# A change to a kernel

A Trainium2 kernel in Tile. Each change is traced through the code before it is run; then its result is given, and at the end why.

## The inputs

From the reference program:

~~~python
kernel_name = 'mk_xattn_ffn_d2_seqx_r4_5add20'
~~~

The reference program's inputs, by name, type and shape:

~~~text
x: float32 [4, 512, 256]
ctx_1024: float32 [4, 512, 256]
L0_xattn_W_diff: float32 [256, 256]
L0_xattn_b_diff: float32 [256]
L0_xattn_ln_g: float32 [256]
L0_xattn_ln_b: float32 [256]
L0_xattn_W1: float32 [1024, 256]
L0_xattn_b1: float32 [1024]
L0_xattn_W2: float32 [256, 1024]
L0_xattn_b2: float32 [256]
L0_ffn_W_in: float32 [256, 256]
L0_ffn_b_in: float32 [256]
L0_ffn_W_gate: float32 [256, 8]
L0_ffn_b_gate: float32 [8]
L0_ffn_W1: float32 [8, 256, 1024]
L0_ffn_b1: float32 [8, 1024]
L0_ffn_W2: float32 [8, 1024, 256]
L0_ffn_b2: float32 [8, 256]
L0_ffn_W_out: float32 [256, 256]
L0_ffn_b_out: float32 [256]
L1_xattn_Wq: float32 [256, 256]
L1_xattn_bq: float32 [256]
L1_xattn_Wk: float32 [256, 256]
L1_xattn_bk: float32 [256]
L1_xattn_Wv: float32 [256, 256]
L1_xattn_bv: float32 [256]
L1_xattn_Wo: float32 [256, 256]
L1_xattn_bo: float32 [256]
L1_ffn_w_red: float32 [256, 16]
L1_ffn_wg: float32 [8, 16]
L1_ffn_W1: float32 [8, 256, 512]
L1_ffn_b1: float32 [8, 512]
L1_ffn_W2: float32 [8, 512, 256]
L1_ffn_b2: float32 [8, 256]
~~~

## The kernel

This version passes the check below. Parts that the changes do not touch are left out, as marked.

~~~python
from contextlib import ExitStack
from itertools import chain
import numpy as np
import concourse.bacc as bacc
import concourse.bass as bass
import concourse.tile as tile
from concourse import mybir
from concourse._compat import with_exitstack
from concourse.bass import ts
from concourse.bass_utils import run_bass_kernel_spmd
from concourse.masks import make_identity
F32 = mybir.dt.float32
AF = mybir.ActivationFunctionType
ALU = mybir.AluOpType
AX = mybir.AxisListType
I32 = mybir.dt.int32
B, S, D = 4, 512, 256
P = 128
NT = S // P
NC = D // P
HD = 1024
NE = 8
H1 = 512
HEADS, DH = 16, 16
NG = 4
RED = 16
LN_EPS = 1e-5
P_EPS = 1e-8
N = B * S
CAP = N
ROW = D + 1
TT = 256
TILES0 = (2 * N + NE * (TT - 1)) // TT
TILES1 = (N + NE * (TT - 1)) // TT
NOWHERE = 1 << 20
@with_exitstack
def xattn_ffn_kernel(ctx: ExitStack, tc: tile.TileContext, a: dict, out: bass.AP):
    nc = tc.nc
    const = ctx.enter_context(tc.tile_pool(name="const", bufs=1))
    wpool = ctx.enter_context(tc.tile_pool(name="weights", bufs=2))
# ... lines 41 to 46 stand in the diff
    def load_batch(b):
        xb = const.tile([P, NT, D], F32, tag=f"x{b}", name=f"x{b}")
        cb = cpool.tile([P, NT, D + 2], F32, tag=f"c{b}", name=f"c{b}")
        nc.sync.dma_start(xb, a["x"][b].rearrange("(p t) d -> p t d", t=NT))
        nc.sync.dma_start(cb[:, :, 0:D], a["ctx_1024"][b].rearrange("(p t) d -> p t d", t=NT))
        nc.gpsimd.memset(cb[:, :, D : D + 2], 1.0)
        xs.append(xb)
        cs.append(cb)
    load_batch(0)
    ident = const.tile([P, P], F32, tag="ident", name="ident")
    make_identity(nc, ident)
    halved = const.tile([P, NT], F32, tag="halved", name="halved")
    nc.gpsimd.memset(halved, -0.5)
    falling = const.tile([P, NT, NE], F32, tag="falling", name="falling")
    for e in range(NE):
        nc.gpsimd.memset(falling[:, :, e : e + 1], float(NE - e))
    def rows(name, n=D):
        w = const.tile([P, NC, n], F32, tag=name, name=name)
        nc.sync.dma_start(w, a[name].rearrange("(c p) n -> p c n", p=P))
        return w
    def columns(name):
        w = const.tile(list(a[name].shape), F32, tag=name, name=name)
        nc.sync.dma_start(w, a[name])
        return w
    def spread_row(name, n=D):
        w = const.tile([P, n], F32, tag=name, name=name)
        nc.sync.dma_start(w, a[name].partition_broadcast(P))
        return w
    def packed(name):
        padded = wpool.tile([P, NC, HEADS, 32], F32, tag="w1", name=f"{name}_in")
        w = const.tile([P, NC, HEADS, DH], F32, tag=name, name=name)
        nc.sync.dma_start(padded, a[name].rearrange("(c p) (h r) -> p c h r", p=P, r=32))
        for c in range(NC):
            nc.gpsimd.tensor_copy(w[:, c, :, :], padded[:, c, :, 1 : 1 + DH])
        return w.rearrange("p c h d -> p c (h d)")
    def packed_column(name):
        w = const.tile([P, NC], F32, tag=name, name=name)
        for hd in range(HEADS):
            c, r = divmod(hd * DH, P)
            g, j = divmod(hd, 4)
            nc.sync.dma_start(w[r : r + DH, c : c + 1], a[name][32 * j + 1 : 32 * j + 1 + DH, g : g + 1])
        return w
    def load_w1(ap, n):
        w = wpool.tile([P, NC, n], F32, tag="w1", name="w1")
        nc.sync.dma_start(w, ap.rearrange("(c p) n -> p c n", p=P))
        return w
    def load_w2(ap, n):
# ... lines 94 to 119 stand in the diff
        before, before, pattern=[[1, P]], compare_op=ALU.is_gt, fill=0.0, base=0, channel_multiplier=-1
    )
    ones = const.tile([P, P], F32, tag="ones", name="ones")
    nc.gpsimd.memset(ones, 1.0)
    region = const.tile([P, NT, NE], F32, tag="region", name="region")
    full = const.tile([P, NE, CAP // TT], F32, tag="full", name="full")
    number = const.tile([P, TILES0, NE], F32, tag="number", name="number")
# ... lines 127 to 139 left out
    PIECES = 16
    def clear(layer):
        n = (NE + 1) * CAP // PIECES
        for i in range(PIECES):
            piece = nc.sync.dma_start(
                sent[layer][i * n : (i + 1) * n, :].rearrange("(p r) w -> p r w", p=P),
                nowhere.unsqueeze(1).to_broadcast([P, n // P, ROW]),
            )
            tc.keep_in_program_order(piece)
# ... lines 149 to 171 stand in the diff
            ps = psT.tile([P, S], F32, tag="psT", name="psTr")
            for t in range(NT):
                nc.tensor.transpose(ps[:, ts(t, P)], src[:, t, ts(c, P)], ident)
            if finish is not None:
                finish(dst[:, c, :], ps, c)
            elif c % 2:
# ... lines 178 to 274 stand in the diff
            more = small.tile([P, NE, CAP // TT], F32, tag="more", name="more")
            nc.vector.tensor_tensor(more, over(n, CAP // TT), full, ALU.is_gt)
            count = small.tile([P, NE], F32, tag="count", name="count")
            nc.vector.tensor_reduce(count, more, AX.X, ALU.add)
            end = small.tile([P, NE], F32, tag="end", name="end")
            nc.vector.tensor_tensor_scan(end, ones[:, 0:NE], count, 0.0, ALU.mult, ALU.add)
            past = small.tile([P, TILES0, NE], F32, tag="past", name="past")
            e = small.tile([P, TILES0], F32, tag="e_of", name="e_of")
# ... lines 283 to 301 left out
        def tiles(self, n_tiles, usual, n, w1_all, w2_all, b1_all, b2_all, func, tp, midp, pm_pool, po_pool, also):
            def load(i):
                e = nc.sync.value_load(self.expert[0:1, i : i + 1], min_val=0, max_val=NE - 1)
                row = nc.sync.value_load(self.row[0:1, i : i + 1], min_val=0, max_val=NE * CAP)
                rows = tp.tile([P, TT // P, ROW], F32, tag="rows", name="rows")
# ... lines 307 to 315 left out
                ps = psT.tile([P, NC, TT // P, P], F32, tag="psT", name="psIn")
# ... lines 317 to 322 left out
            def give(rows, w2, b2, mid):
                y = tp.tile([P, TT // P, D], F32, tag="y", name="y")
                def take(u, po):
                    nc.vector.tensor_tensor(y[:, u, :], po, b2, ALU.add)
                    i = nc.gpsimd.indirect_dma_start(
                        out=came[self.layer][:, :],
                        out_offset=bass.IndirectOffsetOnAxis(ap=rows[:, u, D:ROW].bitcast(I32), axis=0),
                        in_=y[:, u, :],
                        in_offset=None,
                        bounds_check=came[self.layer].shape[0] - 1,
                        oob_is_err=False,
# ... lines 334 to 337 left out
            def run(first, last):
                rows, w1, w2, b1, b2 = load(first)
                inT = turn(rows)
                for i in range(first, last):
                    mid = hidden(w1, n, inT, b1, func, midp, pm_pool)
                    now = rows, w2, b2, mid
                    if i + 1 < last:
                        rows, w1, w2, b1, b2 = load(i + 1)
# ... lines 346 to 351 left out
    def hidden(w1, n, inT, bias, func, midp, psum):
        m = inT.shape[2]
        mid = midp.tile([P, n // P, m], F32, tag="mid", name="mid")
        for k in range(n // P):
            pm = psum.tile([P, m], F32, tag="pm", name="pm")
            for c in range(NC):
                nc.tensor.matmul(pm, w1[:, c, ts(k, P)], inT[:, c, :], start=c == 0, stop=c == NC - 1)
            if func == AF.Relu and k % 2:
                nc.vector.tensor_scalar(mid[:, k, :], pm, bias[:, k : k + 1], 0.0, ALU.add, ALU.max)
            else:
                nc.scalar.activation(mid[:, k, :], pm, func, bias=bias[:, k : k + 1])
        return mid
    def project(mid, w2, psum, use):
        n = mid.shape[1]
        for t in range(mid.shape[2] // P):
            po = psum.tile([P, D], F32, tag="po", name="po")
# ... lines 368 to 385 stand in the diff
    def negated(dst, ps, c):
        if c % 2:
            nc.scalar.mul(dst, ps, -1.0)
        else:
            nc.vector.tensor_scalar(dst, ps, -1.0, None, ALU.mult)
    def affine(dst, ps, c):
        nc.vector.tensor_scalar(dst, ps, ln_g_col[:, c : c + 1], ln_b_col[:, c : c + 1], ALU.mult, ALU.add)
    with tc.tile_pool(name="l0a", bufs=2) as lp, tc.tile_pool(name="l0tmp", bufs=2) as tp, tc.tile_pool(
        name="l0mid", bufs=1
# ... lines 395 to 423 stand in the diff
                pm = pm_pool.tile([P, S], F32, tag="pm", name="pm_sid")
                for c in range(NC):
                    nc.tensor.matmul(pm, lT[:, c, ts(m, P)], dT[:, c, :], start=c == 0, stop=c == NC - 1)
                nc.scalar.activation(es[:, m, :], pm, AF.Exp, scale=-1.0 / D**0.5)
                yield
            neg = tp.tile([P, NT, D], F32, tag="neg", name="neg", bufs=1)
            for t in range(NT):
                pf = po_pool.tile([P, D + 2], F32, tag="po", name="pf")
# ... lines 432 to 439 left out
            diffT = lp.tile([P, NC, S], F32, tag="lT", name="diffT")
# ... lines 441 to 443 left out
            for t in range(NT):
                pd = po_pool.tile([P, D], F32, tag="po", name="pd")
                for c in range(NC):
                    nc.tensor.matmul(pd, diffT[:, c, ts(t, P)], wdT[:, c, :], start=c == 0, stop=c == NC - 1)
                nc.vector.tensor_tensor(f[:, t, :], pd, q[:, t, :], ALU.add)
                yield
        def perceive(b):
            xb, f = xs[b], fs[b]
# ... lines 452 to 457 stand in the diff
            yield
            mid = midp.tile([P, HD // P, S], F32, tag="mid", name="mid")
            for k in range(HD // P):
                pm = pm_pool.tile([P, S], F32, tag="pm", name="pm")
                for c in range(NC):
# ... lines 463 to 468 stand in the diff
                    nc.tensor.matmul(
                        po, mid[:, k, ts(t, P)], w2_mlp[:, k, :], start=k == 0, stop=k == HD // P - 1
                    )
# ... lines 472 to 482 stand in the diff
            vc = wpool.tile([P, NT, D], F32, tag="w2", name="vc")
            cT, kc = kc[:, 0, :, :], kc[:, 1, :, :]
            for c in range(NC):
                ps = psT.tile([P, S], F32, tag="psT", name="psTr1")
                for t in range(NT):
                    nc.tensor.transpose(ps[:, ts(t, P)], cb[:, t, ts(c, P)], ident)
                nc.scalar.copy(cT[:, c, :], ps)
                yield
            for m in range(NC):
                ps = psT.tile([P, S], F32, tag="psT", name="pk")
                for c in range(NC):
                    nc.tensor.matmul(ps, wk[:, c, ts(m, P)], cT[:, c, :], start=c == 0, stop=c == NC - 1)
                nc.scalar.activation(kc[:, m, :], ps, AF.Identity, bias=bk[:, m : m + 1])
                yield
            nc.sync.dma_start(keys[b].rearrange("(m p) s -> p m s", p=P), kc)
            for t in range(0, NT, 2):
                pv = psT.tile([P, 2, D], F32, tag="psT", name="pv")
                for u in range(2):
                    for c in range(NC):
                        nc.tensor.matmul(
                            pv[:, u, :], cT[:, c, ts(t + u, P)], wv[:, c, :], start=c == 0, stop=c == NC - 1
                        )
                    yield
                nc.vector.tensor_tensor(
                    vc[:, t : t + 2, :], pv, bv.unsqueeze(1).to_broadcast([P, 2, D]), ALU.add
# ... lines 508 to 525 stand in the diff
    def places(pool):
        i = len(kTs)
        kT = pool.tile([P, NG, S], F32, tag=f"kT{i}", name=f"kT{i}")
        qT = pool.tile([P, NG, S], F32, tag=f"qT{i}", name=f"qT{i}")
        va = pool.tile([P, NT, HEADS, 32], F32, tag=f"va{i}", name=f"va{i}")
        kTs.append(kT)
        qTs.append(qT)
        vas.append(va)
# ... lines 534 to 540 left out
    def fetch(b):
        kT, va = kTs[b % 2], vas[b % 2]
        for hd in range(HEADS):
            g, r = divmod(hd, 4)
            tc.keep_in_program_order(
                nc.sync.dma_start(kT[32 * r + 1 : 32 * r + 1 + DH, g, :], keys[b][hd * DH : (hd + 1) * DH, :])
            )
            if r == 3:
                yield
        vc = heads.tile([P, NT, HEADS, DH], F32, tag="vc", name="vc1")
        tc.keep_in_program_order(nc.sync.dma_start(vc.rearrange("p t h d -> p (t h d)"), values[b]))
        yield
# ... lines 553 to 603 stand in the diff
            tp, midp, pm_pool, po_pool, early,
        )
        back = came[0].rearrange("(k b p t) d -> k b p t d", k=2, b=B, t=NT)
        for b in range(B):
            y1 = tp.tile([P, NT, D], F32, tag="xn", name="y1")
            y2 = tp.tile([P, NT, D], F32, tag="tT", name="y2")
            nc.sync.dma_start(y1, back[0, b])
            nc.sync.dma_start(y2, back[1, b])
            for t in range(NT):
                nc.vector.tensor_scalar(y1[:, t, :], y1[:, t, :], shares[b][:, 0, t : t + 1], None, ALU.mult)
                nc.vector.scalar_tensor_tensor(
                    y1[:, t, :], y2[:, t, :], shares[b][:, 1, t : t + 1], y1[:, t, :], ALU.mult, ALU.add
                )
            aT = xtp.tile([P, NC, S], F32, tag="xnT", name="aT")
            transposed(aT, y1)
            def add_x(t, po, xb=xs[b]):
                nc.vector.tensor_tensor(xb[:, t, :], po, xb[:, t, :], ALU.add)
# ... lines 621 to 627 stand in the diff
    ) as ps_pool:
        AHEAD = 2
# ... lines 630 to 639 stand in the diff
                for t in range(NT):
                    nc.tensor.transpose(ps[:, ts(t, P)], src[:, t, ts(c, P)], ident)
                nc.scalar.copy(dst[:, c, :], ps)
                yield
        def prepare(b):
            xb = xs[b]
            xn = sp.tile([P, NT, D], F32, tag="xn", name="xn1")
            xnT = xtp.tile([P, NC, S], F32, tag="xnT", name="xnT1")
# ... lines 648 to 652 left out
            for m in range(NC):
                ps = psT.tile([P, S], F32, tag="psT", name="pq")
# ... lines 655 to 658 left out
        def place(b):
# ... lines 660 to 665 left out
            for hd in range(HEADS):
                g, r = divmod(hd, 4)
                m, at = divmod(hd * DH, P)
# ... lines 669 to 698 left out
            pt = psT.tile([P, S], F32, tag="psT", name="pt")
# ... lines 700 to 712 left out
        def divide(i, avs):
            b, g = divmod(i, NG)
            if g == 0:
                ctxs[b] = lp.tile([P, NT, HEADS, DH], F32, tag="ctx", name="ctx")
            ps = psT.tile([P, NT, 4, 32], F32, tag="psT", name="psCtx")
# ... lines 718 to 727 left out
        def finish(b):
            xb = xs[b]
            cxT = xtp.tile([P, NC, S], F32, tag="xnT", name="cxT")
            yield from flipped(cxT, ctxs[b].rearrange("p t h d -> p t (h d)"), "psTr2")
            for t in range(0, NT, 2):
                po = psT.tile([P, 2, D], F32, tag="psT", name="po1")
                for u in range(2):
                    for c in range(NC):
                        nc.tensor.matmul(
                            po[:, u, :], cxT[:, c, ts(t + u, P)], wo[:, c, :], start=c == 0, stop=c == NC - 1
                        )
# ... lines 739 to 781 stand in the diff
            nc.gpsimd.memset(nms[i], 0.0)
        side = []
        exs = {}
        def step():
            while side and next(side[0], "end") == "end":
                side.pop(0)
        with tc.manual_schedule(engines={mybir.EngineType.PE}):
# ... lines 789 to 794 left out
            for i in range(-AHEAD, groups + 1):
                if (i + AHEAD) % NG == 0 and (i + AHEAD) // NG + 1 < B:
                    side.append(prepare((i + AHEAD) // NG + 1))
                for n in range(2 * NT):
# ... lines 799 to 807 left out
                            av = psT.tile([P, S], F32, tag="psT", name="av")
                        weigh(i, t, av)
                    if n == 0 and i >= 0 and i % NG == 0 and i // NG + 1 < B:
                        place(i // NG + 1)
                    if n == 1 and 0 <= i + 1 < groups:
                        put_greatest(i + 1)
                    elif n == 3 and i > 0:
                        divide(i - 1, avs)
                        if i % NG == 0:
                            side += [finish(i // NG - 1), choose(i // NG - 1)]
                    else:
                        step()
                    if n % 4 == 3 and 0 <= i:
                        next(clear1, None)
            while side:
                step()
    with tc.tile_pool(name="f1tmp", bufs=2) as tp, tc.tile_pool(
        name="f1mid", bufs=2
# ... lines 826 to 832 stand in the diff
        )
        back = came[1].rearrange("(b p t) d -> b p t d", b=B, t=NT)
        for b in range(B):
            y1 = tp.tile([P, NT, D], F32, tag="y1", name="y1")
            nc.sync.dma_start(y1, back[b])
# ... lines 838 to 885 left out
~~~

## The check

Each version is built for the chip and then run in the instruction-level simulator with its race detector on. The run must end, and the outputs must be finite and agree with the reference within bounds. A version can fail by a data race, a semaphore race, a deadlock, NaN or inf, wrong values, a read of memory that it has not written, or a refusal by the build. The simulator fills memory that was never written with NaN and refuses most reads of bytes that still belong to an earlier tile. Tile gives a tile its slot at its first write; tiles of one tag take their slots in the order in which the code first writes them, while other ready work may be reordered; a deadlock over slots is found when the kernel is built. The race detector takes semaphore waits and drains, with what follows from them, as order. Queue order serves between TensorE's matmuls and transposes, except in the row-tile case below; on another engine it does not order a compute instruction's write after an earlier compute instruction's read, whatever the distance. It also counts as data races, when nothing orders them, two engines on one PSUM bank and 32-partition quadrant, reads included; two matmuls from different row tiles of one tiling mode into one bank and quadrant; and two Pool instructions in which different Q7 cores both read or both write the same 16 partitions, the cores being counted from each operand's start partition. A wait on an engine's compute instruction covers its earlier compute instructions. Most reads of SBUF or PSUM bytes last written under another tensor's name are refused, padding included.

## Change 1, to the kernel above

~~~diff
--- before.py
+++ after.py
@@ -41,6 +41,7 @@
     small = ctx.enter_context(tc.tile_pool(name="small", bufs=3))
     xtp = ctx.enter_context(tc.tile_pool(name="xnT", bufs=2))
     psT = ctx.enter_context(tc.tile_pool(name="psT", bufs=2, space=bass.MemoryType.PSUM))
+    fp0 = ctx.enter_context(tc.tile_pool(name="f0", bufs=1))
     layer0 = ExitStack()
     cpool = layer0.enter_context(tc.tile_pool(name="context", bufs=1))
     xs, cs = [], []
@@ -94,26 +95,31 @@
         w = wpool.tile([P, n // P, D], F32, tag="w2", name="w2")
         nc.sync.dma_start(w, ap.rearrange("(k p) n -> p k n", p=P))
         return w
+    wk, wv = packed("Wk_pad"), rows("L1_xattn_Wv")
+    bk, bv = packed_column("bk_pad"), spread_row("L1_xattn_bv")
+    load_batch(1)
     wdT = rows("WdT")
     b_diff = spread_row("L0_xattn_b_diff")
-    load_batch(1)
     ln_g_col, ln_b_col = columns("ln_g_col"), columns("ln_b_col")
     w1_mlp, b1_mlp = load_w1(a["W1T"], HD), columns("b1_mlp_col")
     b2_mlp, w2_mlp = spread_row("L0_xattn_b2"), load_w2(a["W2T"], HD)
     ln_g, ln_b = spread_row("L0_xattn_ln_g"), spread_row("L0_xattn_ln_b")
-    wk, wv = packed("Wk_pad"), rows("L1_xattn_Wv")
-    bk, bv = packed_column("bk_pad"), spread_row("L1_xattn_bv")
+    w_in = const.tile([P, NC, D + NE], F32, tag="w_in", name="w_in")
+    nc.sync.dma_start(w_in[:, :, 0:D], a["L0_ffn_W_in"].rearrange("(c p) n -> p c n", p=P))
+    w_gate, b_in = rows("L0_ffn_W_gate", NE), columns("b_in_col")
+    b_gate = spread_row("L0_ffn_b_gate", NE)
     load_batch(2)
     load_batch(3)
-    w_in, w_gate, w_out = rows("L0_ffn_W_in"), rows("L0_ffn_W_gate", NE), rows("L0_ffn_W_out")
-    b_in, b_gate, b_out = columns("b_in_col"), spread_row("L0_ffn_b_gate", NE), spread_row("L0_ffn_b_out")
-    wq, bo = packed("Wq_pad"), spread_row("L1_xattn_bo")
-    bq = packed_column("bq_pad")
-    wo = const.tile([P, NC, D], F32, tag="wo", name="wo")
-    for hd in range(HEADS):
-        c, r = divmod(hd * DH, P)
-        nc.sync.dma_start(wo[r : r + DH, c, :], a["Wo_pad"][32 * hd + 1 : 32 * hd + 1 + DH, :])
-    w_red, wg = rows("L1_ffn_w_red", RED), columns("L1_ffn_wg")
+    def load_later():
+        w_out, b_out = rows("L0_ffn_W_out"), spread_row("L0_ffn_b_out")
+        wq, bo = packed("Wq_pad"), spread_row("L1_xattn_bo")
+        bq = packed_column("bq_pad")
+        wo = const.tile([P, NC, D], F32, tag="wo", name="wo")
+        for hd in range(HEADS):
+            c, r = divmod(hd * DH, P)
+            nc.sync.dma_start(wo[r : r + DH, c, :], a["Wo_pad"][32 * hd + 1 : 32 * hd + 1 + DH, :])
+        w_red, wg = rows("L1_ffn_w_red", RED), columns("L1_ffn_wg")
+        return w_out, b_out, wq, bo, bq, wo, w_red, wg
     before = const.tile([P, P], F32, tag="before", name="before")
     nc.gpsimd.memset(before, 1.0)
     nc.gpsimd.affine_select(
@@ -149,23 +155,27 @@
             yield
     keys = [tc.dram_tile([D, S], F32, name=f"keys{b}") for b in range(B)]
     values = [tc.dram_tile([P, NT * D], F32, name=f"values{b}") for b in range(B)]
+    def pad(n):
+        for _ in range(n):
+            yield
     def over(v, n):
         return v.unsqueeze(2).to_broadcast([P, v.shape[1], n])
-    def per_token(v):
-        return v.unsqueeze(1).to_broadcast([P, NT, v.shape[1]])
-    def normalize(dst, src, engine=None):
+    def per_token(v, n=NT):
+        return v.unsqueeze(1).to_broadcast([P, n, v.shape[1]])
+    def normalize(dst, src, engine=None, tts=range(NT)):
         stats = small.tile([P, NT, nc.vector.BN_STATS_DIM], F32, tag="stats", name="stats")
         mv = small.tile([P, NT, nc.vector.BN_AGGR_DIM], F32, tag="mv", name="mv")
         var = small.tile([P, NT], F32, tag="var", name="var")
         rstd = small.tile([P, NT], F32, tag="rstd", name="rstd")
-        for t in range(NT):
+        these = slice(tts[0], tts[-1] + 1)
+        for t in tts:
             nc.vector.bn_stats(stats[:, t, :], src[:, t, 0:D])
             nc.vector.bn_aggr(mv[:, t, :], stats[:, t, :])
-        nc.vector.tensor_scalar(var, mv[:, :, 1], LN_EPS, None, ALU.add)
-        nc.gpsimd.tensor_tensor(rstd, var, halved, ALU.pow)
-        for t in range(NT):
+        nc.vector.tensor_scalar(var[:, these], mv[:, these, 1], LN_EPS, None, ALU.add)
+        nc.gpsimd.tensor_tensor(rstd[:, these], var[:, these], halved[:, these], ALU.pow)
+        for t in tts:
             (engine or nc.vector).tensor_scalar(
-                dst[:, t, :], src[:, t, 0:D], mv[:, t, 0:1], rstd[:, t : t + 1], ALU.subtract, ALU.mult
+                dst[:, t, 0:D], src[:, t, 0:D], mv[:, t, 0:1], rstd[:, t : t + 1], ALU.subtract, ALU.mult
             )
     def transposed(dst, src, finish=None):
         for c in range(NC):
@@ -178,97 +188,71 @@
                 nc.scalar.copy(dst[:, c, :], ps)
             else:
                 nc.vector.tensor_copy(dst[:, c, :], ps)
-    def softmax(p, lg):
-        m = small.tile([P, NT], F32, tag="sm_m", name="sm_m")
-        z = small.tile([P, NT, NE], F32, tag="sm_z", name="sm_z")
+    def first_max(lg, ones, k):
+        n = lg.shape[1]
+        m = small.tile([P, n], F32, tag=f"fm_m{k}", name=f"fm_m{k}")
+        key = small.tile([P, n, NE], F32, tag=f"fm_k{k}", name=f"fm_k{k}")
+        top = small.tile([P, n], F32, tag=f"fm_t{k}", name=f"fm_t{k}")
         nc.vector.tensor_reduce(m, lg, AX.X, ALU.max)
-        nc.vector.tensor_tensor(z, lg, over(m, NE), ALU.subtract)
-        nc.scalar.activation(z, z, AF.Exp)
-        s = small.tile([P, NT], F32, tag="sm_s", name="sm_s")
-        r = small.tile([P, NT], F32, tag="sm_r", name="sm_r")
-        nc.vector.tensor_reduce(s, z, AX.X, ALU.add)
-        nc.vector.reciprocal(r, s)
-        nc.vector.tensor_tensor(p, z, over(r, NE), ALU.mult)
-    def first_max(p, which):
-        m = small.tile([P, NT], F32, tag=f"fm_m{which}", name=f"fm_m{which}")
-        key = small.tile([P, NT, NE], F32, tag=f"fm_k{which}", name=f"fm_k{which}")
-        top = small.tile([P, NT], F32, tag=f"fm_t{which}", name=f"fm_t{which}")
-        one = small.tile([P, NT, NE], F32, tag=f"fm_o{which}", name=f"fm_o{which}")
-        nc.vector.tensor_reduce(m, p, AX.X, ALU.max)
-        nc.vector.tensor_tensor(key, p, over(m, NE), ALU.is_equal)
-        nc.vector.tensor_tensor(key, key, falling, ALU.mult)
+        nc.vector.tensor_tensor(key, lg, over(m, NE), ALU.is_equal)
+        nc.vector.tensor_tensor(key, key, falling[:, 0:n, :], ALU.mult)
         nc.vector.tensor_reduce(top, key, AX.X, ALU.max)
-        nc.vector.tensor_tensor(one, key, over(top, NE), ALU.is_equal)
-        return m, one
+        nc.vector.tensor_tensor(ones[:, :, k, :], key, over(top, NE), ALU.is_equal)
+        return m
     class Dispatch:
-        def __init__(self, layer, pool, psum, tag):
+        def __init__(self, layer, pool):
             self.layer, self.pool, self.group = layer, pool, f"send{layer}"
-            self.psum, self.tag = psum, tag
             self.seen = pool.tile([P, NT + 1, NE], F32, tag="seen0", name="seen0")
             nc.vector.memset(self.seen[:, 0, :], 0.0)
-        def rows_of(self, b, T, picks, bufs=2):
-            rows = []
+        def rows_of(self, b, picks, pool):
+            self.rows = []
             for k in range(picks):
-                r = self.pool.tile([P, NT, ROW], F32, tag=f"rows{k}", name=f"rows{k}", bufs=bufs)
+                r = pool.tile([P, NT, ROW], F32, tag=f"rows{k}", name=f"rows{k}", bufs=1)
                 nc.gpsimd.iota(
                     r[:, :, D:ROW].bitcast(I32), pattern=[[1, NT], [0, 1]], base=k * N + b * S, channel_multiplier=NT
                 )
-                rows.append(r)
-            self.rows = rows
-            for half in range(2):
-                ps = psT.tile([P, 2, NC, P], F32, tag="psT", name="psRow")
-                for t in range(2):
-                    for c in range(NC):
-                        nc.tensor.transpose(ps[:, t, c, :], T[:, c, ts(2 * half + t, P)], ident)
-                for k, r in enumerate(rows):
-                    dst = r[:, 2 * half : 2 * half + 2, 0:D]
-                    src = ps.rearrange("p t c n -> p t (c n)")
-                    if k or picks == 1:
-                        nc.scalar.copy(dst, src)
-                    else:
-                        nc.vector.tensor_copy(dst, src)
-                yield
-        def send(self, b, ones_of):
+                self.rows.append(r)
+            return self.rows
+        def send(self, b, tts, chosen, psum, tag):
             pool, seen = self.pool, self.seen
-            for t in range(NT):
-                for k, one in enumerate(ones_of):
-                    nc.vector.tensor_tensor(seen[:, t + 1, :], seen[:, t + (k > 0), :], one[:, t, :], ALU.add)
-            both = ones_of[0]
-            if len(ones_of) == 2:
-                both = small.tile([P, NT, NE], F32, tag="both", name="both")
-                nc.vector.tensor_tensor(both, ones_of[0], ones_of[1], ALU.add)
-            rank = self.psum.tile([P, NT, NE], F32, tag=self.tag, name="rank")
+            n, picks = chosen.shape[1:3]
+            these = slice(tts[0], tts[-1] + 1)
+            both = chosen[:, :, 0, :]
+            if picks == 2:
+                both = small.tile([P, n, NE], F32, tag="both", name="both")
+                nc.vector.tensor_tensor(both, chosen[:, :, 0, :], chosen[:, :, 1, :], ALU.add)
+            for t in tts:
+                nc.vector.tensor_tensor(seen[:, t + 1, :], seen[:, t, :], both[:, t - tts[0], :], ALU.add)
+            rank = psum.tile([P, n, NE], F32, tag=tag, name="rank")
             nc.tensor.matmul(rank, before, both, start=True, stop=False)
-            nc.tensor.matmul(rank, ones, seen[:, 0:NT, :], start=False, stop=True)
-            place = small.tile([P, NT, NE], F32, tag="place", name="place")
-            nc.vector.tensor_tensor(place, rank, region, ALU.add)
-            slots = []
-            for k, one in enumerate(ones_of):
-                mine = small.tile([P, NT, NE], F32, tag=f"mine{k}", name=f"mine{k}")
-                at = small.tile([P, NT], F32, tag=f"at{k}", name=f"at{k}")
-                slot = pool.tile([P, NT], I32, tag=f"slot{k}", name=f"slot{k}", bufs=2)
-                nc.vector.tensor_tensor(mine, place, one, ALU.mult)
-                nc.vector.tensor_reduce(at, mine, AX.X, ALU.add)
-                nc.vector.tensor_copy(slot, at)
-                slots.append(slot)
-            for t in range(NT):
+            nc.tensor.matmul(rank, ones, seen[:, these, :], start=False, stop=True)
+            place = small.tile([P, n, NE], F32, tag="place", name="place")
+            mine = small.tile([P, n, picks, NE], F32, tag="mine", name="mine")
+            at = small.tile([P, n, picks], F32, tag="at", name="at")
+            slot = pool.tile([P, n, picks], I32, tag="slot", name="slot", bufs=2)
+            nc.vector.tensor_tensor(place, rank, region[:, 0:n, :], ALU.add)
+            nc.vector.tensor_tensor(
+                mine, chosen, place.unsqueeze(2).to_broadcast([P, n, picks, NE]), ALU.mult
+            )
+            nc.vector.tensor_reduce(at, mine, AX.X, ALU.add)
+            nc.vector.tensor_copy(slot, at)
+            for t in tts:
                 for k, r in enumerate(self.rows):
                     i = nc.gpsimd.indirect_dma_start(
                         out=sent[self.layer][:, :],
-                        out_offset=bass.IndirectOffsetOnAxis(ap=slots[k][:, t : t + 1], axis=0),
+                        out_offset=bass.IndirectOffsetOnAxis(ap=slot[:, t - tts[0], k : k + 1], axis=0),
                         in_=r[:, t, :],
                         in_offset=None,
-                        bounds_check=(NE + 1) * CAP - 1,
-                        oob_is_err=False,
                     )
                     tc.declare_no_dep(i.ins, group=self.group, reason="rows of their own")
                     tc.add_to_no_dep_group(self.group, i.ins)
-            nxt = pool.tile([P, NT + 1, NE], F32, tag=f"seen{(b + 1) % 2}", name=f"seen{b + 1}")
-            nc.vector.tensor_copy(nxt[:, 0, :], seen[:, NT, :])
-            self.seen = nxt
-        def plan(self, tiles):
+            if tts[-1] == NT - 1:
+                nxt = pool.tile([P, NT + 1, NE], F32, tag=f"seen{(b + 1) % 2}", name=f"seen{b + 1}")
+                nc.vector.tensor_copy(nxt[:, 0, :], seen[:, NT, :])
+                self.seen = nxt
+        def plan(self, psum, tag):
             pool = self.pool
-            pn = self.psum.tile([P, NE], F32, tag=self.tag, name="pn")
+            pn = psum.tile([P, NE], F32, tag=tag, name="pn")
             nc.tensor.matmul(pn, ones, self.seen[:, 0, :], start=True, stop=True)
             n = small.tile([P, NE], F32, tag="n", name="n")
             nc.vector.tensor_copy(n, pn)
@@ -368,18 +352,17 @@
             for k in range(n):
                 nc.tensor.matmul(po, mid[:, k, ts(t, P)], w2[:, k, :], start=k == 0, stop=k == n - 1)
             use(t, po)
-    def probabilities(p, log, src, pool):
-        th = pool.tile([P, NT, D], F32, tag="th", name="th")
+    def probabilities(p, log, src):
         s = small.tile([P, NT], F32, tag="pr_s", name="pr_s")
         r = small.tile([P, NT], F32, tag="pr_r", name="pr_r")
-        nc.scalar.activation(th, src, AF.Tanh)
+        nc.scalar.activation(p, src, AF.Tanh)
         yield
-        nc.vector.tensor_scalar(th, th, 0.499, 0.5, ALU.mult, ALU.add)
-        nc.vector.tensor_reduce(s, th, AX.X, ALU.add)
+        nc.vector.tensor_scalar(p, p, 0.499, 0.5, ALU.mult, ALU.add)
+        nc.vector.tensor_reduce(s, p, AX.X, ALU.add)
         nc.vector.tensor_scalar(s, s, P_EPS, None, ALU.add)
         nc.vector.reciprocal(r, s)
         for t in range(NT):
-            nc.vector.tensor_scalar(p[:, t, :], th[:, t, :], r[:, t : t + 1], P_EPS, ALU.mult, ALU.max)
+            nc.vector.tensor_scalar(p[:, t, :], p[:, t, :], r[:, t : t + 1], P_EPS, ALU.mult, ALU.max)
         yield
         nc.scalar.activation(log, p, AF.Ln)
         yield
@@ -395,29 +378,32 @@
     ) as midp, tc.tile_pool(
         name="l0p_m", bufs=3, space=bass.MemoryType.PSUM
     ) as pm_pool, tc.tile_pool(name="l0p_o", bufs=3, space=bass.MemoryType.PSUM) as po_pool:
-        fs = {}
-        def attend(b):
+        qs, ps_, logs, fs = {}, {}, {}, {}
+        def front(b):
             xb, cb = xs[b], cs[b]
-            q = lp.tile([P, NT, D], F32, tag="q", name=f"q{b}")
-            qp = tp.tile([P, NT, D], F32, tag="qp", name="qp")
-            ql = tp.tile([P, NT, D], F32, tag="ql", name="ql")
+            q = qs[b] = lp.tile([P, NT, D], F32, tag="q", name=f"q{b}")
+            qp = ps_[b] = tp.tile([P, NT, D], F32, tag="qp", name="qp")
+            ql = logs[b] = tp.tile([P, NT, D], F32, tag="ql", name="ql")
             kp = tp.tile([P, NT, D], F32, tag="kp", name="kp", bufs=1)
             kl = tp.tile([P, NT, D], F32, tag="kl", name="kl", bufs=1)
             normalize(q, xb)
             yield
-            of_q, of_k = probabilities(qp, ql, q, tp), probabilities(kp, kl, cb[:, :, 0:D], tp)
+            of_q, of_k = probabilities(qp, ql, q), probabilities(kp, kl, cb[:, :, 0:D])
             for _ in of_k:
                 next(of_q)
                 yield
-            nc.gpsimd.tensor_tensor(qp, qp, kp, ALU.subtract)
+            nc.vector.tensor_tensor(qp, qp, kp, ALU.subtract)
+            nc.gpsimd.tensor_tensor(q, q, per_token(b_diff), ALU.add)
+            yield
             nc.vector.tensor_tensor(ql, ql, kl, ALU.subtract)
-            nc.gpsimd.tensor_tensor(q, q, per_token(b_diff), ALU.add)
+            yield
+        def attend(b):
+            cb, q = cs[b], qs[b]
             dT = xtp.tile([P, NC, S], F32, tag="xnT", name="dT")
             lT = lp.tile([P, NC, S], F32, tag="lT", name="lT")
-            yield
-            transposed(dT, qp)
-            yield
-            transposed(lT, ql)
+            transposed(dT, ps_[b])
+            yield
+            transposed(lT, logs[b])
             yield
             es = lp.tile([P, NT, S], F32, tag="es", name="es", bufs=1)
             for m in range(NT):
@@ -452,6 +438,7 @@
             h = tp.tile([P, NT, D], F32, tag="h", name="h", bufs=1)
             normalize(h, f)
             nc.gpsimd.tensor_tensor(f, f, per_token(b2_mlp), ALU.add)
+            nc.gpsimd.tensor_tensor(xb, xb, per_token(ln_b), ALU.add)
             yield
             hT = xtp.tile([P, NC, S], F32, tag="xnT", name="hT")
             transposed(hT, h, affine)
@@ -463,6 +450,7 @@
                     nc.tensor.matmul(pm, w1_mlp[:, c, ts(k, P)], hT[:, c, :], start=c == 0, stop=c == NC - 1)
                 nc.scalar.activation(mid[:, k, :], pm, AF.Gelu, bias=b1_mlp[:, k : k + 1])
                 yield
+            o = tp.tile([P, NT, D], F32, tag="h", name="o", bufs=1)
             for t in range(NT):
                 po = po_pool.tile([P, D], F32, tag="po", name="po")
                 for k in range(HD // P):
@@ -472,11 +460,107 @@
                     if k % 4 == 3:
                         yield
                 nc.vector.tensor_tensor(f[:, t, :], po, f[:, t, :], ALU.add)
-            o = tp.tile([P, NT, D], F32, tag="h", name="o", bufs=1)
-            normalize(o, f)
-            nc.gpsimd.tensor_tensor(o, o, per_token(ln_g), ALU.mult)
-            nc.gpsimd.tensor_tensor(xb, xb, per_token(ln_b), ALU.add)
-            nc.gpsimd.tensor_tensor(xb, xb, o, ALU.add)
+                if t % 2:
+                    two = range(t - 1, t + 1)
+                    normalize(o, f, tts=two)
+                    for dst, x, y, op in (o, o, per_token(ln_g, 2), ALU.mult), (xb, xb, o, ALU.add):
+                        y = y[:, t - 1 : t + 1, :] if y is o else y
+                        nc.vector.tensor_tensor(dst[:, t - 1 : t + 1, :], x[:, t - 1 : t + 1, :], y, op)
+                    made.add((b, t // 2))
+        def gate_weights():
+            ps = psT.tile([P, NC, D], F32, tag="psT", name="psW")
+            for m in range(NC):
+                for c in range(NC):
+                    nc.tensor.transpose(ps[:, m, ts(c, P)], w_in[:, c, ts(m, P)], ident)
+            turned = xtp.tile([P, NC, D], F32, tag="xnT", name="turned")
+            nc.scalar.copy(turned, ps)
+            b_all = xtp.tile([P, NC, P], F32, tag="xnT", name="b_all")
+            nc.vector.tensor_copy(b_all, b_in.unsqueeze(2).to_broadcast([P, NC, P]))
+            yield
+            pg = psT.tile([P, NC, NE], F32, tag="psT", name="pw")
+            for c in range(NC):
+                for m in range(NC):
+                    nc.tensor.matmul(
+                        pg[:, c, :], turned[:, m, ts(c, P)], w_gate[:, m, :], start=m == 0, stop=m == NC - 1
+                    )
+            nc.vector.tensor_copy(w_in[:, :, D : D + NE], pg)
+            pb = psT.tile([P, D + NE], F32, tag="psT", name="pb")
+            for c in range(NC):
+                nc.tensor.matmul(pb[:, ts(c, P)], b_all[:, c, :], ident, start=True, stop=True)
+            for c in range(NC):
+                nc.tensor.matmul(pb[:, D : D + NE], b_all[:, c, :], w_gate[:, c, :], start=c == 0, stop=c == NC - 1)
+            nc.vector.tensor_copy(b_row, pb)
+            nc.vector.tensor_tensor(b_row[:, D : D + NE], b_row[:, D : D + NE], b_gate, ALU.add)
+            yield
+        def select_weights():
+            sq = small.tile([NE, RED], F32, tag="wg_sq", name="wg_sq")
+            nrm = small.tile([NE, 1], F32, tag="wg_n", name="wg_n")
+            nc.vector.tensor_tensor(sq, wg, wg, ALU.mult)
+            nc.vector.tensor_reduce(nrm, sq, AX.X, ALU.add)
+            nc.vector.tensor_scalar(nrm, nrm, 1e-8, None, ALU.max)
+            nc.gpsimd.tensor_tensor(nrm, nrm, halved[0:NE, 0:1], ALU.pow)
+            nc.vector.tensor_scalar(sq, wg, nrm, None, ALU.mult)
+            yield
+            pw = psT.tile([P, S], F32, tag="psT", name="pw")
+            nc.tensor.transpose(pw[0:RED, D : D + NE], sq, ident[0:NE, 0:NE])
+            for c in range(NC):
+                nc.tensor.transpose(pw[0:RED, ts(c, P)], w_red[:, c, :], ident)
+            turned = xtp.tile([P, NC, S], F32, tag="xnT", name="turned")
+            nc.vector.tensor_copy(turned[0:RED, 0, 0 : D + NE], pw[0:RED, 0 : D + NE])
+            yield
+            pg = psT.tile([P, NC, NE], F32, tag="psT", name="pw")
+            for c in range(NC):
+                nc.tensor.matmul(
+                    pg[:, c, :], turned[0:RED, 0, ts(c, P)], turned[0:RED, 0, D : D + NE], start=True, stop=True
+                )
+            nc.vector.tensor_copy(w_sel, pg)
+            yield
+        def choose(b, half):
+            while (b, half) not in made:
+                yield
+            xb, two = xs[b], range(2 * half, 2 * half + 2)
+            these = slice(2 * half, 2 * half + 2)
+            if half == 0:
+                xns[b] = tp.tile([P, NT, D], F32, tag="neg", name="xn", bufs=1)
+                send.rows_of(b, 2, tp)
+            xn, to = xns[b], list(send.rows)
+            normalize(xn, xb, tts=two)
+            yield
+            ps = psT.tile([P, NC, 2, P], F32, tag="psT", name="psGate")
+            for c in range(NC):
+                for u, t in enumerate(two):
+                    nc.tensor.transpose(ps[:, c, u, :], xn[:, t, ts(c, P)], ident)
+            xnT = tp.tile([P, NC, 2 * P], F32, tag="gT", name="gT", bufs=1)
+            nc.scalar.copy(xnT, ps.rearrange("p c u n -> p c (u n)"))
+            yield
+            lg = small.tile([P, 2, NE], F32, tag="lg", name="lg")
+            pts = []
+            for u, t in enumerate(two):
+                pt = po_pool.tile([P, D + NE], F32, tag="po", name="pt")
+                for c in range(NC):
+                    nc.tensor.matmul(pt, xnT[:, c, ts(u, P)], w_in[:, c, :], start=c == 0, stop=c == NC - 1)
+                nc.vector.tensor_tensor(lg[:, u, :], pt[:, D : D + NE], b_row[:, D : D + NE], ALU.add)
+                nc.vector.tensor_tensor(to[0][:, t, 0:D], pt[:, 0:D], b_row[:, 0:D], ALU.add)
+            nc.scalar.copy(to[1][:, these, 0:D], to[0][:, these, 0:D])
+            yield
+            chosen = small.tile([P, 2, 2, NE], F32, tag="chosen", name="chosen")
+            m1 = first_max(lg, chosen, 0)
+            rest = small.tile([P, 2, NE], F32, tag="rest", name="rest")
+            nc.vector.scalar_tensor_tensor(rest, chosen[:, :, 0, :], -1e30, lg, ALU.mult, ALU.add)
+            m2 = first_max(rest, chosen, 1)
+            yield
+            send.send(b, two, chosen, po_pool, "po")
+            nc.gpsimd.tensor_tensor(xb[:, these, :], xb[:, these, :], per_token(b_out, 2), ALU.add)
+            yield
+            if half == 0:
+                shares.append(fp0.tile([P, 2, NT], F32, tag=f"share{b}", name=f"share{b}"))
+            share = shares[b][:, :, these]
+            nc.vector.tensor_tensor(share[:, 1, :], m2, m1, ALU.subtract)
+            nc.scalar.activation(share[:, 1, :], share[:, 1, :], AF.Exp)
+            nc.vector.tensor_scalar(share[:, 0, :], share[:, 1, :], 1.0, None, ALU.add)
+            nc.vector.reciprocal(share[:, 0, :], share[:, 0, :])
+            nc.vector.tensor_tensor(share[:, 1, :], share[:, 1, :], share[:, 0, :], ALU.mult)
+            yield
         def remember(b):
             cb = cs[b]
             kc = wpool.tile([P, 2, NC, S], F32, tag="w1", name="kc")
@@ -508,18 +592,26 @@
                 )
                 yield
             nc.sync.dma_start(values[b], vc.rearrange("p t d -> p (t d)"))
-        def part(steps, n):
-            for _ in range(n):
-                next(steps, None)
-                yield
         def together(*steps):
             steps = [x for x in steps if x is not None]
             while steps:
                 steps = [x for x in steps if next(x, "end") != "end"]
+        made, xns, shares = set(), {}, []
+        send = Dispatch(0, fp0)
+        w_sel = fp0.tile([P, NC, NE], F32, tag="w_sel", name="w_sel")
+        b_row = fp0.tile([P, D + NE], F32, tag="b_row", name="b_row")
+        both = lambda b: chain(choose(b, 0), choose(b, 1))
         clear0 = clear(0)
-        together(attend(0))
-        for b in range(B):
-            together(perceive(b), attend(b + 1) if b + 1 < B else None, remember(b), part(clear0, PIECES // B))
+        together(front(0))
+        together(remember(0))
+        together(attend(0), remember(1), front(1))
+        w_out, b_out, wq, bo, bq, wo, w_red, wg = load_later()
+        together(gate_weights())
+        together(select_weights())
+        together(perceive(0), attend(1), front(2), clear0)
+        together(perceive(1), both(0), attend(2), front(3))
+        together(perceive(2), both(1), attend(3))
+        together(perceive(3), both(2), remember(2), both(3), remember(3))
     layer0.close()
     heads = ctx.enter_context(tc.tile_pool(name="heads", bufs=1))
     kTs, vas, qTs = [], [], []
@@ -553,51 +645,12 @@
         for t in range(NT):
             tc.keep_in_program_order(nc.gpsimd.tensor_copy(va[:, t, :, 1 : 1 + DH], vc[:, t, :, :]))
             yield
-    with tc.tile_pool(name="f0", bufs=1) as fp, tc.tile_pool(name="f0tmp", bufs=2) as tp, tc.tile_pool(
+    with tc.tile_pool(name="f0tmp", bufs=2) as tp, tc.tile_pool(
         name="f0mid", bufs=2
     ) as midp, tc.tile_pool(
         name="f0p_m", bufs=3, space=bass.MemoryType.PSUM
     ) as pm_pool, tc.tile_pool(name="f0p_o", bufs=3, space=bass.MemoryType.PSUM) as po_pool:
-        send = Dispatch(0, fp, po_pool, "po")
-        shares = []
-        for b in range(B):
-            xb = xs[b]
-            xn = tp.tile([P, NT, D], F32, tag="xn", name="xn")
-            normalize(xn, xb)
-            nc.gpsimd.tensor_tensor(xb, xb, per_token(b_out), ALU.add)
-            xnT = xtp.tile([P, NC, S], F32, tag="xnT", name="xnT")
-            transposed(xnT, xn)
-            tT = tp.tile([P, NC, S], F32, tag="tT", name=f"tT{b}")
-            for m in range(NC):
-                pm = pm_pool.tile([P, S], F32, tag="pm", name="pm_in")
-                for c in range(NC):
-                    nc.tensor.matmul(pm, w_in[:, c, ts(m, P)], xnT[:, c, :], start=c == 0, stop=c == NC - 1)
-                nc.vector.tensor_scalar(tT[:, m, :], pm, b_in[:, m : m + 1], None, ALU.add)
-            pg = po_pool.tile([P, NT, NE], F32, tag="po", name="pg")
-            for t in range(NT):
-                for c in range(NC):
-                    nc.tensor.matmul(
-                        pg[:, t, :], tT[:, c, ts(t, P)], w_gate[:, c, :], start=c == 0, stop=c == NC - 1
-                    )
-            lg = small.tile([P, NT, NE], F32, tag="lg", name="lg")
-            nc.vector.tensor_tensor(lg, pg, per_token(b_gate), ALU.add)
-            p = small.tile([P, NT, NE], F32, tag="p", name="p")
-            softmax(p, lg)
-            m1, one1 = first_max(p, 1)
-            rest = small.tile([P, NT, NE], F32, tag="rest", name="rest")
-            nc.vector.scalar_tensor_tensor(rest, one1, -2.0, p, ALU.mult, ALU.add)
-            m2, one2 = first_max(rest, 2)
-            tot = small.tile([P, NT], F32, tag="tot", name="tot")
-            nc.vector.tensor_tensor(tot, m1, m2, ALU.add)
-            nc.vector.reciprocal(tot, tot)
-            share = fp.tile([P, 2, NT], F32, tag=f"share{b}", name=f"share{b}")
-            nc.vector.tensor_tensor(share[:, 0, :], m1, tot, ALU.mult)
-            nc.vector.tensor_tensor(share[:, 1, :], m2, tot, ALU.mult)
-            shares.append(share)
-            for _ in send.rows_of(b, tT, 2):
-                pass
-            send.send(b, [one1, one2])
-        send.plan(TILES0)
+        send.plan(po_pool, "po")
         early = chain(places(heads), fetch(0))
         send.tiles(
             TILES0, 2 * N // TT + 4, HD, a["L0_ffn_W1"], a["L0_ffn_W2"], a["b1_0_col"], a["L0_ffn_b2"], AF.Relu,
@@ -621,7 +674,6 @@
             project(aT, w_out, po_pool, add_x)
     after = ExitStack()
     fp = after.enter_context(tc.tile_pool(name="f1", bufs=1))
-    wgT = fp.tile([RED, NE], F32, tag="wgT", name="wgT")
     shares1 = []
     with tc.tile_pool(name="l1a", bufs=2) as lp, tc.tile_pool(name="l1s", bufs=1) as sp, tc.tile_pool(
         name="l1p_s", bufs=6, space=bass.MemoryType.PSUM
@@ -630,10 +682,7 @@
         groups = B * NG
         ctxs, qcs = {}, {}
         clear1 = clear(1)
-        send = Dispatch(1, fp, psT, "psT")
-        def pad(n):
-            for _ in range(n):
-                yield
+        send = Dispatch(1, fp)
         def flipped(dst, src, name):
             for c in range(NC):
                 ps = psT.tile([P, S], F32, tag="psT", name=name)
@@ -739,43 +788,31 @@
                 nc.vector.tensor_tensor(xb[:, t : t + 2, :], po, xb[:, t : t + 2, :], ALU.add)
                 yield
         def choose(b):
-            xn = sp.tile([P, NT, D], F32, tag="xn", name="xn2")
+            (to,) = send.rows_of(b, 1, fp)
             xnT = xtp.tile([P, NC, S], F32, tag="xnT", name="xnT2")
-            normalize(xn, xs[b], nc.gpsimd if b < B - 1 else nc.vector)
+            normalize(to, xs[b], nc.gpsimd if b < B - 1 else nc.vector)
             yield from pad(2)
-            yield from flipped(xnT, xn, "psTr3")
-            pr = psT.tile([P, S], F32, tag="psT", name="pr")
-            for c in range(NC):
-                nc.tensor.matmul(pr[0:RED, :], w_red[:, c, :], xnT[:, c, :], start=c == 0, stop=c == NC - 1)
-            xr = sp.tile([RED, S], F32, tag="xr", name="xr")
-            nc.vector.tensor_copy(xr, pr[0:RED, :])
-            yield
-            yield from send.rows_of(b, xnT, 1, bufs=1)
+            yield from flipped(xnT, to, "psTr3")
             pg = psT.tile([P, NT, NE], F32, tag="psT", name="pg1")
             for t in range(NT):
-                nc.tensor.matmul(pg[:, t, :], xr[:, ts(t, P)], wgT, start=True, stop=True)
+                for c in range(NC):
+                    nc.tensor.matmul(
+                        pg[:, t, :], xnT[:, c, ts(t, P)], w_sel[:, c, :], start=c == 0, stop=c == NC - 1
+                    )
             lg = small.tile([P, NT, NE], F32, tag="lg", name="lg1")
             nc.vector.tensor_copy(lg, pg)
-            p = small.tile([P, NT, NE], F32, tag="p", name="p1")
-            softmax(p, lg)
-            m1, one1 = first_max(p, 1)
+            chosen = small.tile([P, NT, 1, NE], F32, tag="chosen", name="chosen1")
+            m1 = first_max(lg, chosen, 0)
+            yield from pad(2)
+            send.send(b, range(NT), chosen, psT, "psT")
             score = fp.tile([P, NT], F32, tag=f"score{b}", name=f"score{b}")
-            nc.vector.tensor_copy(score, m1)
+            z = small.tile([P, NT, NE], F32, tag="z", name="z")
+            nc.vector.tensor_tensor(z, lg, over(m1, NE), ALU.subtract)
+            nc.scalar.activation(z, z, AF.Exp)
+            nc.vector.tensor_reduce(score, z, AX.X, ALU.add)
+            nc.vector.reciprocal(score, score)
             shares1.append(score)
-            yield from pad(2)
-            send.send(b, [one1])
-            yield
-        sq = small.tile([NE, RED], F32, tag="wg_sq", name="wg_sq")
-        nrm = small.tile([NE, 1], F32, tag="wg_n", name="wg_n")
-        nc.vector.tensor_tensor(sq, wg, wg, ALU.mult)
-        nc.vector.tensor_reduce(nrm, sq, AX.X, ALU.add)
-        nc.scalar.activation(nrm, nrm, AF.Sqrt)
-        nc.vector.tensor_scalar(nrm, nrm, 1e-4, None, ALU.max)
-        nc.vector.reciprocal(nrm, nrm)
-        nc.vector.tensor_scalar(sq, wg, nrm, None, ALU.mult)
-        pw = psT.tile([P, S], F32, tag="psT", name="pw")
-        nc.tensor.transpose(pw[0:RED, 0:NE], sq, ident[0:NE, 0:NE])
-        nc.vector.tensor_copy(wgT, pw[0:RED, 0:NE])
+            yield
         nms = []
         for i in range(2):
             nms.append(sp.tile([P, NT, 4, 32], F32, tag=f"nm{i}", name="nm"))
@@ -826,7 +863,7 @@
     ) as midp, tc.tile_pool(
         name="f1p_m", bufs=3, space=bass.MemoryType.PSUM
     ) as pm_pool, tc.tile_pool(name="f1p_o", bufs=3, space=bass.MemoryType.PSUM) as po_pool:
-        send.plan(TILES1)
+        send.plan(psT, "psT")
         send.tiles(
             TILES1, N // TT + 3, H1, a["L1_ffn_W1"], a["L1_ffn_W2"], a["b1_1_col"], a["L1_ffn_b2"], AF.Gelu,
             tp, midp, pm_pool, po_pool, iter(()),
~~~

### Trace

Step 1, the hunks in order.
- Pool `fp0` ("f0", bufs=1) opens before `layer0` and lives to the end.
- Loads are reordered. `w_in` grows to [P, 2, 264]; its last 8 columns are not loaded. `load_later()` takes the later weights; its `packed("Wq_pad")` uses tag w1.
- `pad` moves up; `normalize` takes `tts`.
- `softmax` goes; `first_max` writes `ones[:, :, k, :]`. `Dispatch.send` works on `tts` with a 4-D `chosen`, one `slot` tile, no bounds check; `plan` takes psum and tag.
- `probabilities` works in place, without `th`.
- `attend` splits into `front` and `attend`.
- `perceive` finishes two token blocks at a time and fills `made`.
- New `gate_weights`, `select_weights` and layer-0 `choose`: tags psT, xnT, neg, gT, po, rows0/1.
- New `together` schedule; the separate gating loop goes.
- Layer-1 `choose` uses `w_sel` and `rows_of(b, 1, fp)`.

Step 2, w_in's unwritten columns. `nc.vector.tensor_copy(w_in[:, :, D : D + NE], pg)` runs in `gate_weights`, before any `choose`. With ps[n, m, 128c+p] = W_in[128c+p, 128m+n], `turned[:, m, ts(c, P)]` as lhsT times `w_gate[:, m, :]` gives rows c of W_in·W_gate, as wanted. `pb[:, ts(c, P)]` is b_all.T @ ident, so every row holds b_in[128c+n]; columns 256..263 hold b_in·W_gate. All 264 columns are written before `tensor_copy(b_row, pb)`. Accumulation groups in the bank run one after another, so a later start clears bits only of finished groups (the Trainium skill, PSUM page). 264 fp32 are 1056 bytes, within one bank.

Step 3, select_weights. max(sum, 1e-8)^-0.5 equals 1/max(sqrt(sum), 1e-4). `pw[0:RED, D:D+NE]` and two [16, 128] blocks are all written, and exactly `[0:RED, 0:D+NE]` is copied. Both kinds of transpose start at SBUF row 0. The following K=16 matmuls read only rows 0:16 of `turned`, which were written. `w_sel` = W_red·wg_normalised, the former product.

Step 4, ranks. For half 0, tts = 0,1: seen[1], seen[2] are written and `seen[:, 0:2]` read. For half 1, seen[3], seen[4] are written and `seen[:, 2:4]` read; t == 3 then starts the next tile. Old code added one1 and one2 separately with the same sum. `mine` has three free dims (2, 2, 8) with place broadcast over picks; the Trainium skill names a three-pattern 3-D layout for tensor_tensor, so it fits. Slots are below NE·CAP, so the dropped bounds check removes nothing used. All 16 pieces of `clear0` are traced in the perceive(0) round set, before the first send; dependencies on `sent` order them.

Step 5, shares. e = exp(m2−m1), share0 = 1/(1+e), share1 = e·share0, equal to p1/(p1+p2) and p2/(p1+p2). In layer 1, score = 1/Σexp(lg−m), the greatest probability. `-1e30` times one plus lg stays finite. Folding the matrices changes rounding; a near-tied pick could flip, with small probability.

Step 6, xb. ln_b is added after `front(b)` has normalised xb, whose value lives on in q. `y is o` selects the slice for the second operation only; per_token(ln_g, 2) is already two blocks. In `choose`, b_out is added to a half only after that half is normalised, so the rows are right.

Step 7, does tag neg (one slot) lock up? In together(perceive(1), both(0), attend(2), front(3)), xn0 is first written in round 1, half 1 is written in round 7, and its last read is the psGate transposes in round 8. attend(2): dT round 1, lT round 2, pm 3 to 6, neg from round 7. neg waits for xn0's release, which needs psGate of round 8. A cycle would need attend's diffT psT tile ahead of that psGate, hence no yield between `neg` and `transposed(diffT...)`. Those lines (432 to 439, 441 to 443) are partly left out. With one yield there, both(0) comes first in round 8 and the cycle is absent. Of po, only pf tiles wait, and psGate needs none. No printed line makes the cycle; it remains a doubt.

Step 8, w1 in the last round set. w1_mlp holds one slot, kc2 the other. remember(3) transposes into psT in rounds 1 and 2 and its copies wait for kc3's slot, so both psT slots can be held. What frees w1_mlp is perceive(3)'s hidden matmuls: hT's psT tiles come in round 2 before remember(3)'s second, and rounds 3 to 10 need only pm and mid. w1_mlp is released, kc3 gets its slot, and the wait ends.

Step 9, w2 likewise. vc3 waits for vc2 or w2_mlp. remember(3)'s pv holds one psT slot; remember(2)'s second pv is first written in round 8 ahead of remember(3)'s second and takes the other. Its add completes vc2, the DMA frees it, and vc3 proceeds. The psGate of round 8 passes through the single free slot, since gT was freed by round 3's matmuls.

Step 10, rows0/1 with one slot. both(2) sends last in round 11; perceive(3) adds (3, 0) in round 15, and only then `send.rows` is replaced. `shares[3]` is appended after `shares[2]`. `choose(3, 1)` finds (3, 1), added in perceive's final segment.

Step 11, q, qp, ql have two slots: front(2) reuses those of batch 0 after attend(0), front(3) those of batch 1 after attend(1). In `front`, both probability generators yield three times, so `next(of_q)` never raises. Tanh, Ln and the in-place subtractions are tracked accesses.

Step 12, space in layer 0. `th` frees 8192 bytes; rows0, rows1 and gT add 4112 + 4112 + 2048 = 10272. Growth is 2080, plus 64 for w_in and a few KiB of fp0. A rough total, with f taken as its own pair, is about 202 thousand bytes of about 208 KiB. Omitted tiles keep the exact sum from being formed, so the margin is thin but not shown to be exceeded. PSUM is 2+3+3 = 8 banks; no new tag.

Step 13, layer 1. `to` is normalised into columns 0:D, iota fills column D, and the send reads all 257. The one slot is reused after the earlier batch's sends, which need no later PE work. `pg` and `rank` are one psT tile per step and are evacuated in it. `plan` no longer takes `tiles`; the printed body uses TILES0, and the rest is left out.

Step 14, weighing. No certain fault was found. Remaining doubts are the slot order of neg against psT, SBUF space, and a routing flip. The riskiest new access is xn0 sharing neg's slot, closed by psGate in round 8 preceding attend's step of that round. The forecast is a pass.

Verdict before the run: it passes the check (chance of passing: 77 in 100).

### Result

The version produced NaN or inf.

~~~text
NonfiniteError: came1_221 has 8704 nan elements, 6.640625%
~~~

## Trying a fix

The message finds 8704 NaN elements, 6.640625% of 131072: 34 rows of 256 among one batch's 512, so 34 tokens never came back through `came[1]`. The trace followed `clear0` but not `clear1`. `clear1` traces two of its 16 pieces per group from i = 0, 1152 rows each. `finish(0)` and `choose(0)` enter `side` at i = 4, n = 3. The change leaves six yields before `send.send` instead of nine, moving batch 0's send from i = 6, n = 5 to i = 6, n = 0, if `prepare(2)` has likely ended. Piece 12, rows 13824 to 14975, is traced at i = 6, n = 3. It then overwrites batch 0's rows of expert 7, likely from 14336. All pieces must precede the first send; a denser clear supplies this without delaying `choose`.

~~~diff
--- before.py
+++ after.py
@@ -855,5 +855,5 @@
                     else:
                         step()
-                    if n % 4 == 3 and 0 <= i:
+                    if n % 2 and 0 <= i:
                         next(clear1, None)
             while side:
~~~

Four pieces per group put all 16 in the trace by i = 3, n = 7, before `choose(0)` is even appended at i = 4, so no send can be overwritten and every token keeps its row. No tile or byte is added. The denser clears share the sync queue with other ordered DMAs but need only `nowhere` and `sent[1]`. What remains is a fault behind the NaN, such as a near-tied route or a race reported later. A pass is likely. Chance of passing: 88 in 100.

The patched version passed the check.

The pass confirms that the clears' placement brought the NaN, and the patch cures it. The chip was not tried. Which expert was hit, and that `prepare(2)` had ended, stay guesses at left-out lines. "All pieces must precede the first send" is too strong: the starting kernel passed with three pieces after it. The patch gives up spreading the clears over i = 0 to 7; they now share i = 0 to 3. No other printed place needs the mend.

## Why change 1 failed

The rule comes from the code: a clear traced after a send erases what it covers, even when the two are properly ordered. Before the change, pacing and table layout protected these lines: the last three pieces reached only ranks that batch 0 could not have, if each expert has CAP rows. A chip would lose the tokens too, reading whatever `came[1]` held (not run).

The trace in hindsight. Step 13 followed the new layer-1 `choose` but did not set its `send` against `next(clear1, None)`. Step 4 made that check for `clear0` only.

The three yields that went are the one after `xr` and two inside `yield from send.rows_of(b, xnT, 1, bufs=1)`. With them, the send came just after the thirteenth piece. The three pieces still to come started at row 14976, rank 640 of the last expert if its region starts at 7·CAP, which batch 0's 512 tokens cannot reach.

Counting two pieces per `i` against six `step()` calls per `i` would have exposed the lost margin, which the patched version restores by finishing the clears before `choose(0)` joins `side`. The doubts weighed in step 14 (slot order, SBUF space, a routing flip) were not what the run reported.

To carry over. When a change adds or removes yields in a generator that is stepped beside another, recount which step its writes now fall in against any paced clear of the same DRAM table; tracked dependencies keep program order, they do not choose it.
